# A change to a kernel

A Trainium2 kernel in Tile for eight cores. Each change is traced through the code before it is run; then its result is given, and at the end why.

## The inputs

From the reference program:

~~~python
kernel_name = 'mk_seq_preln_d1_jaxref_r8_926a77'
~~~

The reference program's inputs, by name, type and shape, before any split over the cores:

~~~text
L0_attn_hidden_states: bfloat16 [8, 512, 256]
L0_attn_wq: bfloat16 [256, 256]
L0_attn_wk: bfloat16 [256, 256]
L0_attn_wv: bfloat16 [256, 256]
L0_attn_wo: bfloat16 [256, 256]
L0_attn_rel_pos: bfloat16 [127, 8]
L0_ffn_w_gate_up: bfloat16 [2048, 256]
L0_ffn_w_proj: bfloat16 [256, 1024]
~~~

## The kernel

This version passes the check below.

~~~python
import math
import numpy as np
import ml_dtypes
import concourse.bass as bass
import concourse.tile as tile
from concourse import mybir
F32 = mybir.dt.float32
BF16 = mybir.dt.bfloat16
ALU = mybir.AluOpType
ACT = mybir.ActivationFunctionType
AX = mybir.AxisListType
ENG = mybir.EngineType
S = 512
D = 256
NH = 32
HD = 8
NJ = 8
SQ8 = math.sqrt(8.0)
KAPPA = 2.4
BAND = 252
ND = 4
NB = 4
GROUP = [list(range(8))]
def input_shard_spec():
    ax = ("core_a", "core_b", "hbm")
    return {
        "L0_attn_hidden_states": (ax, None, None),
        "L0_ffn_w_gate_up": (ax, None),
        "L0_ffn_w_proj": (None, ax),
    }
def _constants():
    q = np.arange(512)
    par = (np.arange(128) // 32) % 2
    kc = np.zeros((128, 512), np.float32)
    sm = np.zeros((16, 642), np.float32)
    for g in range(4):
        kc[32 * g + 8:32 * g + 16] = -2.0
        kc[32 * g + 16:32 * g + 24] = 1.0
        for r in range(2):
            for c in range(4):
                kc[32 * g + 24 + 4 * r + c] = (q // 128) == c
    for kind in range(2):
        for r in range(2):
            for c in range(4):
                p = 8 * kind + 4 * r + c
                for g in range(4):
                    sm[p, 32 * g + 24 + 4 * r + c] = 1.0
                sm[p, 128:640] = (q > c * 128 + 189) if kind == 0 else (q < c * 128 - 62)
                sm[p, 640] = float(r == 1)
                sm[p, 641] = 1.0 if r == 0 else -1.0
    ea = np.zeros((128, 132), np.float32)
    ea[:, 0:128] = np.eye(128)
    ea[:, 128] = np.where((np.arange(128) % 32) // 8 == 1, 0.0, -3e38)
    ea[:, 129] = par == 0
    ea[:, 130] = par == 1
    j = np.arange(380)
    sel = np.zeros((128, 380), np.float32)
    sel[np.clip(252 - j, 0, 126), j] = 1.0
    eb = np.concatenate([sel, np.eye(128)[::-1]], axis=1)
    k2 = np.stack([kc * (par == 0)[:, None], kc * (par == 1)[:, None]], axis=1)
    bf = ml_dtypes.bfloat16
    return sm.astype(bf), ea.astype(bf), eb.astype(bf), kc.astype(bf), k2.astype(bf)
def kernel(tc, ins, outs):
    nc = tc.nc
    V, A, T, G = nc.vector, nc.scalar, nc.tensor, nc.gpsimd
    x_in = ins["L0_attn_hidden_states"]
    out = outs[0]
    sm_np, ea_np, eb_np, kc_np, k2_np = _constants()
    sm_d = nc.inline_tensor(sm_np, name="csm")
    ea_d = nc.inline_tensor(ea_np, name="cea")
    eb_d = nc.inline_tensor(eb_np, name="ceb")
    kc_d = nc.inline_tensor(kc_np, name="ckc")
    k2_d = nc.inline_tensor(k2_np, name="ck2")
    scr_k = nc.dram_tensor("scr_k", [128, S], BF16)
    scr_q = nc.dram_tensor("scr_q", [4, 128, S], BF16)
    brow_d = nc.dram_tensor("brow_scratch", [1, 384], BF16)
    with (
        tc.sbuf_pool(name="persist", bufs=1) as pp,
        tc.sbuf_pool(name="work", bufs=2) as wk,
        tc.sbuf_pool(name="epool", bufs=28) as ep,
        tc.psum_pool(name="ps_s", bufs=2) as ps,
        tc.psum_pool(name="ps_v", bufs=1) as pv,
        tc.psum_pool(name="ps_m", bufs=3) as pm,
        tc.manual_schedule(engines={ENG.PE, ENG.DVE, ENG.Activation, ENG.Pool, ENG.SP}),
    ):
        x = pp.tile([128, 4, D], BF16, name="x")
        wraw = {}
        def load_x(h):
            nc.sync.dma_start(out=x[:, 2 * h:2 * h + 2, :],
                              in_=x_in[0, 256 * h:256 * h + 256, :].rearrange("(t p) d -> p t d", p=128))
        def load_w(n, e):
            wraw[n] = pp.tile([128, 2, D], BF16, name="raw_" + n)
            e.dma_start(out=wraw[n][:], in_=ins["L0_attn_" + n][:, :].rearrange("(c p) d -> p c d", p=128))
        ea = pp.tile([128, 132], BF16, name="ea")
        eb = pp.tile([128, 508], BF16, name="eb")
        kconst = pp.tile([128, S], BF16, name="kconst")
        sm = pp.tile([16, 642], BF16, name="sm")
        rp = pp.tile([127, HD], BF16, name="rp")
        rp16 = pp.tile([16, HD], BF16, name="rp16")
        rpa = ins["L0_attn_rel_pos"][:, :]
        load_w("wk", nc.scalar)
        nc.scalar.dma_start(out=ea[:], in_=ea_d[:, :])
        load_x(0)
        load_w("wq", nc.sync)
        load_x(1)
        nc.sync.dma_start(out=rp16[:], in_=bass.AP(rpa.tensor, 0, [[126 * HD, 2], [0, 8], [1, HD]]))
        nc.sync.dma_start(out=sm[:], in_=sm_d[:, :])
        nc.sync.dma_start(out=kconst[:], in_=kc_d[:, :])
        nc.sync.dma_start(out=rp[:], in_=rpa)
        nc.sync.dma_start(out=eb[:], in_=eb_d[:, :])
        load_w("wv", nc.sync)
        load_w("wo", nc.sync)
        wg = pp.tile([128, 2, D], BF16, name="wg")
        nc.sync.dma_start(out=wg[:], in_=ins["L0_ffn_w_gate_up"][:, :].rearrange("(c p) d -> p c d", p=128))
        wpj = pp.tile([128, 2, 128], BF16, name="wpj")
        nc.sync.dma_start(out=wpj[:], in_=ins["L0_ffn_w_proj"][:, :].rearrange("(c p) d -> p c d", p=128))
        ident = ea[:, 0:128]
        flip = eb[:, 380:508]
        wz = pp.tile([128, 512], BF16, name="wz")
        V.memset(wz[:], 0.0)
        def warm(n, cols=512):
            p = pv.tile([128, 512], F32, name="v")
            for _ in range(n):
                T.matmul(p[:, 0:cols], wz[:, 0:128], wz[:, 0:cols], start=True, stop=True)
        wqT = pp.tile([128, 2, ND, 4, 32], BF16, name="wqT")
        wkT = pp.tile([128, 2, ND, 4, 32], BF16, name="wkT")
        V.memset(wkT[:].bitcast(F32), 0.0)
        V.memset(wqT[:].bitcast(F32), 0.0)
        neghalf = pp.tile([128, 4], F32, name="neghalf")
        G.memset(neghalf[:], -0.5)
        half = pp.tile([128, 2], F32, name="half")
        G.memset(half[:], 0.5)
        erow = pp.tile([1, 384], BF16, name="erow")
        G.memset(erow[:], 0.0)
        vaug = pp.tile([128, 4, NH, 32], BF16, name="vaug")
        ones = pp.tile([128, 1], BF16, name="ones")
        def ln_stats(src, n, pre):
            st = wk.tile([128, n, 6], F32, name=pre + "st")
            mv = wk.tile([128, n, 2], F32, name=pre + "mv")
            ve = wk.tile([128, n], F32, name=pre + "ve")
            for t in range(n):
                V.bn_stats(out=st[:, t, :], in_=src[:, t, :])
            for t in range(n):
                V.bn_aggr(out=mv[:, t, :], in_=st[:, t, :])
            V.tensor_scalar(out=ve[:], in0=mv[:, :, 1], scalar1=1e-5, scalar2=None, op0=ALU.add)
            return mv, ve
        def ln_pow(ve, n, pre):
            rs = wk.tile([128, n], F32, name=pre + "rs")
            G.tensor_tensor(out=rs[:], in0=ve[:], in1=neghalf[:, 0:n], op=ALU.pow)
            return rs
        def ln_norm(src, n, dst, mv, rs):
            for t in range(n):
                V.tensor_scalar(out=dst[:, t, :], in0=src[:, t, :], scalar1=mv[:, t, 0:1],
                                scalar2=rs[:, t:t + 1], op0=ALU.subtract, op1=ALU.mult)
        def wtr(src):
            p = pm.tile([128, 2, D], BF16, name="m")
            for c in range(2):
                for o in range(2):
                    T.transpose(p[:, c, o * 128:(o + 1) * 128], src[:, o, c * 128:(c + 1) * 128], ident)
            return p
        def pad_copy(p, dst, o):
            A.copy(out=dst[:, :, :, :, o:o + 8].rearrange("p c j g d -> p c (j g) d"),
                   in_=p[:, :, 0:32 * ND].rearrange("p c (n d) -> p c n d", d=8))
        warm(6)
        xn = pp.tile([128, 4, D], BF16, name="xn")
        xnT = pp.tile([128, 2, S], BF16, name="xnT")
        sqs = wk.tile([128, 2, D], F32, name="sqs")
        kn = pp.tile([128, 2], F32, name="kn")
        for c in range(2):
            A.activation(out=sqs[:, c, :], in_=wraw["wk"][:, c, :], func=ACT.Square, accum_out=kn[:, c:c + 1])
        mv0, ve0 = ln_stats(x[:, 0:2, :], 2, "a")
        rs0 = ln_pow(ve0, 2, "a")
        G.tensor_tensor(out=kn[:], in0=kn[:], in1=half[:], op=ALU.pow)
        lm = pp.tile([128, 3], F32, name="lm")
        V.tensor_copy(out=lm[:], in_=ea[:, 128:131])
        lim = lm[:, 0:1]
        fr = pp.tile([16, 1], F32, name="fr")
        V.tensor_reduce(out=fr[:], in_=rp16[:], axis=AX.X, op=ALU.add)
        V.tensor_scalar(out=fr[:], in0=fr[:], scalar1=SQ8 / HD, scalar2=None, op0=ALU.mult)
        fh = pp.tile([16, 1], BF16, name="fh")
        V.tensor_copy(out=fh[:], in_=fr[:])
        ln_norm(x[:, 0:2, :], 2, xn[:, 0:2, :], mv0, rs0)
        fb = pp.tile([16, 1], F32, name="fb")
        V.tensor_tensor(out=fb[:], in0=fh[:], in1=sm[:, 641:642], op=ALU.mult)
        wqs = pp.tile([128, 2, D], BF16, name="raw_wqs")
        for c in range(2):
            V.tensor_scalar(out=wqs[:, c, :], in0=wraw["wq"][:, c, :], scalar1=kn[:, c:c + 1], scalar2=KAPPA,
                            op0=ALU.mult, op1=ALU.mult)
        fs = pp.tile([16, 1], F32, name="fs")
        V.scalar_tensor_tensor(out=fs[:], in0=sm[:, 640:641], scalar=fr[:], in1=fb[:], op0=ALU.mult, op1=ALU.add)
        dense = pp.tile([128, 3, 2, 128], BF16, name="dense")
        pwk = wtr(wraw["wk"])
        pad_copy(pwk, wkT, 0)
        pwq = wtr(wraw["wq"])
        pad_copy(pwq, wqT, 0)
        A.copy(out=dense[:, 0], in_=pwk[:, :, 128:256])
        A.copy(out=dense[:, 1], in_=pwq[:, :, 128:256])
        warm(2)
        xp0 = ps.tile([128, 2, 256], BF16, name="s")
        for t in range(2):
            for c in range(2):
                T.transpose(xp0[:, c, t * 128:(t + 1) * 128], xn[:, t, c * 128:(c + 1) * 128], ident)
        V.tensor_copy(out=xnT[:, :, 0:256], in_=xp0[:])
        selT = pp.tile([16, 128], BF16, name="selT")
        V.tensor_scalar(out=selT[:], in0=sm[:, 0:128], scalar1=fs[:], scalar2=None, op0=ALU.mult)
        r = pp.tile([127, 1], F32, name="r")
        V.tensor_reduce(out=r[:], in_=rp[:], axis=AX.X, op=ALU.add)
        st1 = wk.tile([128, 2, 6], F32, name="st1")
        V.bn_stats(out=st1[:, 0, :], in_=x[:, 2, :])
        rh = pp.tile([127, 2], BF16, name="rh")
        V.tensor_copy(out=rh[:, 0:1], in_=r[:])
        warm(1, 256)
        pwqs = wtr(wqs)
        qconst = pp.tile([128, S], BF16, name="qconst")
        pqc = ps.tile([128, S], F32, name="s")
        T.matmul(pqc[:], selT[:], sm[:, 128:640], start=True, stop=True)
        pad_copy(pwqs, wqT, 8)
        pad_copy(pwqs, wqT, 16)
        A.copy(out=qconst[:], in_=pqc[:])
        warm(1, 256)
        G.memset(vaug[:].rearrange("p t h d -> p (t h d)").bitcast(F32), 0.0)
        G.memset(vaug[:, :, :, 8:9], 1.0)
        G.memset(ones[:], 1.0)
        qa = [pp.tile([128, S], BF16, name=f"qa{j}") for j in range(ND)]
        qall = pp.tile([128, NJ - ND, S], BF16, name="qall")
        ka = [pp.tile([128, 2, S], BF16, name=f"ka{j}") for j in range(ND)]
        kd2 = pp.tile([128, 2, NJ - ND, S], BF16, name="kd2")
        qd = pp.tile([128, 4, S], BF16, name="qd")
        def qa_of(j):
            return qa[j] if j < ND else qall[:, j - ND, :]
        def ka_of(j, par):
            return ka[j][:, par, :] if j < ND else kd2[:, par, j - ND, :]
        def proj_mm(j, isq, lo, n):
            w = (wqT if isq else wkT)
            p = pm.tile([128, n], F32, name="m")
            for c in range(2):
                T.matmul(p[:], w[:, c, j, :, :].rearrange("p g d -> p (g d)"), xnT[:, c, lo:lo + n],
                         start=(c == 0), stop=(c == 1))
            return p
        def proj_ev(p, j, isq, lo, n):
            if isq:
                V.scalar_tensor_tensor(out=qa[j][:, lo:lo + n], in0=p[:], scalar=lim, in1=qconst[:, lo:lo + n],
                                       op0=ALU.max, op1=ALU.add)
            else:
                kt = wk.tile([128, n], BF16, name="kt")
                V.tensor_tensor(out=kt[:], in0=p[:], in1=kconst[:, lo:lo + n], op=ALU.add)
                for par in range(2):
                    if j < 2:
                        V.tensor_scalar(out=ka[j][:, par, lo:lo + n], in0=kt[:], scalar1=lm[:, 1 + par:2 + par],
                                        scalar2=None, op0=ALU.mult)
                    else:
                        G.tensor_tensor(out=ka[j][:, par, lo:lo + n], in0=kt[:],
                                        in1=ea[:, 129 + par:130 + par].broadcast_to([128, n]), op=ALU.mult)
        band = pp.tile([128, BAND], BF16, name="band")
        wvT = pp.tile([128, 2, D], BF16, name="wvT")
        woT = pp.tile([128, 2, D], BF16, name="woT")
        ctxn = pp.tile([128, 4, D], BF16, name="ctxn")
        rcs = pp.tile([128, 4, NJ, 4, 1], F32, name="rcs")
        h1 = pp.tile([128, 4, D], F32, name="h1")
        wall = pp.tile([128, 8, 768], BF16, name="wall")
        class Grp:
            pass
        units, glist = [], []
        order = [(0, 256, 0), (256, 256, 0), (0, 256, 1)]
        order += [(128 * b, 128, j) for b in range(NB) for j in range(2 if b < 2 else 1, NJ)]
        for q0, Q, j in order:
            g = Grp()
            g.q0, g.Q, g.j, g.es, g.units = q0, Q, j, {}, []
            g.done = q0 // 128 if j == NJ - 1 else None
            nch = 512 // Q
            for cp in range(4 // nch):
                for gp in range(2):
                    g.units.append(len(units))
                    units.append((g, gp, [cp * nch + k for k in range(nch)]))
            glist.append(g)
        NU = len(units)
        stiles = {}
        def qk(u, dummy=0):
            g, gp, cs = units[u]
            sp = ps.tile([128, 2, len(cs), g.Q], F32, name="s")
            if dummy:
                spf = sp[:].rearrange("p a b q -> p (a b q)")
                T.matmul(spf[:, 0:dummy], wz[:, 0:128], wz[:, 0:dummy], start=True, stop=True)
            for ci, c in enumerate(cs):
                for gg in range(2):
                    T.matmul(sp[:, gg, ci, :], ka_of(g.j, gp)[64 * gg:64 * gg + 64, c * 128:(c + 1) * 128],
                             qa_of(g.j)[64 * gg:64 * gg + 64, g.q0:g.q0 + g.Q], start=True, stop=True,
                             tile_position=(64 * gg, 0))
            stiles[u] = sp
        def expu(u):
            g, gp, cs = units[u]
            e = ep.tile([128, 2, len(cs), g.Q], BF16, name="e")
            A.activation(out=e[:], in_=stiles.pop(u)[:], func=ACT.Exp, scale=1.0 / SQ8)
            for ci, c in enumerate(cs):
                g.es[gp, c] = (e, ci)
        def bandu(u):
            g, gp, cs = units[u]
            e = g.es[gp, cs[0]][0]
            for ci, c in enumerate(cs):
                lo, hi = max(g.q0, c * 128 - 62), min(g.q0 + g.Q, c * 128 + 190)
                if lo < hi:
                    xo = lo - (c * 128 - 62)
                    ee = e[:, :, ci, lo - g.q0:hi - g.q0]
                    eng = G if hi - lo < 100 else V
                    eng.tensor_tensor(out=ee, in0=ee, in1=band[:, None, xo:xo + hi - lo].broadcast_to([128, 2, hi - lo]),
                                      op=ALU.mult)
        def pvc(g, c):
            if c == 0:
                g.po = pv.tile([128, g.Q], F32, name="v")
            for hh in range(4):
                e, ci = g.es[hh % 2, c]
                T.matmul(g.po[32 * hh:32 * hh + 32, :], vaug[:, c, 4 * g.j + hh, :], e[:, hh // 2, ci, :],
                         start=(c == 0), stop=(c == 3), tile_position=(0, 32 * hh))
            if c == 3:
                g.cu = wk.tile([128, g.Q], BF16, name="cu")
                V.tensor_copy(out=g.cu[:], in_=g.po[:])
        def ctx_t(g):
            ntt = g.Q // 128
            g.pt = pm.tile([128, ntt, 4, 32], BF16, name="m")
            for t in range(ntt):
                T.transpose(g.pt[:, t, :, :].rearrange("p g d -> p (g d)"), g.cu[:, t * 128:(t + 1) * 128], ident)
        def ctx_n(g):
            ntt, t0 = g.Q // 128, g.q0 // 128
            rc = rcs[:, t0:t0 + ntt, g.j, :, :]
            V.reciprocal(out=rc, in_=g.pt[:, :, :, 8:9])
            V.tensor_tensor(out=ctxn[:, t0:t0 + ntt, g.j * 32:(g.j + 1) * 32].rearrange("p t (g d) -> p t g d", g=4),
                            in0=g.pt[:, :, :, 0:8], in1=rc.broadcast_to([128, ntt, 4, 8]), op=ALU.mult)
        def scr_rows(t, off):
            return bass.AP(t, off * S, [[32 * S, 16], [S, 8], [1, S]])
        def dense_mm(i):
            p = pm.tile([128, S], F32, name="m")
            for c in range(2):
                T.matmul(p[:], dense[:, i, c, :], xnT[:, c, :], start=(c == 0), stop=(c == 1))
            return p
        def dense_ev(p, i):
            V.tensor_copy(out=qd[:, i, :], in_=p[:])
            if i == 0:
                nc.sync.dma_start(out=scr_k[:, :], in_=qd[:, 0, :])
                for h in range(4):
                    nc.sync.dma_start(out=kd2[32 * h:32 * h + 8, h % 2, :, :],
                                      in_=bass.AP(scr_k, h * 8 * S, [[S, 8], [32 * S, 4], [1, S]]))
                return
            nc.sync.dma_start(out=scr_rows(scr_q, 0 if i == 1 else 16), in_=qd[:, i, :])
            if i == 2:
                V.tensor_scalar(out=qd[:, 3, :], in0=qd[:, 2, :], scalar1=0.0, scalar2=None, op0=ALU.max)
                nc.sync.dma_start(out=scr_rows(scr_q, 8), in_=qd[:, 3, :])
                nc.sync.dma_start(out=qall[:], in_=bass.AP(scr_q, 0, [[S, 128], [128 * S, 4], [1, S]]))
        def qkproj():
            nc.sync.dma_start(out=bass.AP(scr_q, 24 * S, [[S, 8], [32 * S, 16], [1, S]]),
                              in_=qconst[24:32, None, :].broadcast_to([8, 16, S]))
            for par in range(2):
                nc.sync.dma_start(out=kd2[:, par, :, :], in_=bass.AP(k2_d, par * S, [[2 * S, 128], [0, 4], [1, S]]))
            steps = [("d", j, isq) for j in range(1, ND - 1) for isq in (False, True)]
            steps += [("x", 1, 0), ("x", 2, 0), ("x", 0, 0), ("d", ND - 1, False), ("d", ND - 1, True)]
            ev = None
            for kind, a_, b_ in steps + [(None, 0, 0)]:
                if ev:
                    ev()
                if kind == "d":
                    ev = (lambda p, j, q: lambda: proj_ev(p, j, q, 0, 512))(proj_mm(a_, b_, 0, 512), a_, b_)
                elif kind == "x":
                    ev = (lambda p, i: lambda: dense_ev(p, i))(dense_mm(a_), a_)
                yield 1024
        def vproj():
            ev = None
            for t in range(5):
                if ev:
                    A.copy(out=vaug[:, t - 1, :, 0:8], in_=ev[:].rearrange("p (h d) -> p h d", d=8))
                if t < 4:
                    ev = pm.tile([128, D], F32, name="m")
                    for c in range(2):
                        T.matmul(ev[:], xnT[:, c, t * 128:(t + 1) * 128], wvT[:, c, :], start=(c == 0), stop=(c == 1))
                    yield 512
            yield 0
        def ffn_weights():
            q_ = {}
            for nm, src, n in (("g", wg, 512), ("p", wpj, 256)):
                ng = n // 64
                w3 = src[:].rearrange("p c (g e) -> p (c g) e", e=64)
                sm_ = wk.tile([128, ng], F32, name="qsm")
                V.tensor_reduce(out=sm_[:], in_=w3, axis=AX.X, op=ALU.add, apply_absolute_value=True)
                yield 0
                sc = wk.tile([128, ng], BF16, name="qsc")
                V.tensor_scalar(out=sc[:], in0=sm_[:], scalar1=1.0 / 64, scalar2=None, op0=ALU.mult)
                V.tensor_scalar(out=sc[:], in0=sc[:], scalar1=1e-8, scalar2=None, op0=ALU.max)
                hp = wk.tile([128, ng], F32, name="qhp")
                V.tensor_scalar(out=hp[:], in0=sc[:], scalar1=0.5, scalar2=None, op0=ALU.mult)
                hn = wk.tile([128, ng], F32, name="qhn")
                V.tensor_scalar(out=hn[:], in0=sc[:], scalar1=-0.5, scalar2=None, op0=ALU.mult)
                yield 0
                ma = wk.tile([128, ng, 64], BF16, name="qma")
                mb = wk.tile([128, ng, 64], BF16, name="qmb")
                bc = lambda t: t[:].rearrange("p (g o) -> p g o", o=1).broadcast_to([128, ng, 64])
                V.tensor_tensor(out=ma[:], in0=w3, in1=bc(hp), op=ALU.is_gt)
                yield 0
                V.tensor_tensor(out=mb[:], in0=w3, in1=bc(hn), op=ALU.is_lt)
                yield 0
                G.tensor_tensor(out=ma[:], in0=ma[:], in1=mb[:], op=ALU.subtract)
                yield 0
                G.tensor_tensor(out=ma[:], in0=ma[:], in1=bc(sc), op=ALU.mult)
                yield 0
                G.tensor_tensor(out=mb[:], in0=ma[:], in1=w3, op=ALU.subtract)
                yield 0
                wq = wk.tile([128, ng, 64], BF16, name="qw" + nm)
                G.tensor_tensor(out=wq[:], in0=w3, in1=mb[:], op=ALU.add)
                yield 0
                q_[nm] = wq[:].rearrange("p g e -> p (g e)")
            yield 0
            yield 0
            pk = pp.tile([128, 768], BF16, name="pk")
            p = pm.tile([128, 768], BF16, name="m")
            for c in range(2):
                for o in range(2):
                    T.transpose(p[:, c * 256 + o * 128:c * 256 + (o + 1) * 128],
                                q_["g"][:, o * 256 + c * 128:o * 256 + (c + 1) * 128], ident)
            for o in range(2):
                T.transpose(p[:, 512 + o * 128:512 + (o + 1) * 128], q_["p"][:, o * 128:(o + 1) * 128], ident)
            yield 768
            V.tensor_copy(out=pk[:], in_=p[:])
            with tc.collective(replica_groups=GROUP, shared_outs=[wall[:]], sems=1) as cc:
                (recv,) = cc.sems
                inc = cc.remote_dma_broadcast_einops(wall[:], pk[:], remote_sem=recv, repeat="R p f -> S p R f")
                cc.wait_inc(recv, inc, acquire=[wall[:]])
            yield 0
            p = wtr(wraw["wo"])
            yield 512
            V.tensor_copy(out=woT[:], in_=p[:])
            yield 0
        def post(b):
            last = b == NB - 1
            cT = wk.tile([128, 2, 128], BF16, name="cT")
            p = pm.tile([128, 2, 128], BF16, name="m")
            for c in range(2):
                T.transpose(p[:, c, :], ctxn[:, b, c * 128:(c + 1) * 128], ident)
            yield 256
            V.tensor_copy(out=cT[:], in_=p[:])
            yield 0
            ao = pm.tile([128, D], F32, name="m")
            for c in range(2):
                T.matmul(ao[:], cT[:, c, :], woT[:, c, :], start=(c == 0), stop=(c == 1))
            yield 512
            hh = h1[:, b:b + 1, :]
            V.tensor_tensor(out=h1[:, b, :], in0=ao[:], in1=x[:, b, :], op=ALU.add)
            mv, ve = ln_stats(hh, 1, "b")
            rs = ln_pow(ve, 1, "b")
            yield 0
            yield 0
            hn = wk.tile([128, 1, D], BF16, name="hn")
            ln_norm(hh, 1, hn, mv, rs)
            yield 0
            hnT = wk.tile([128, 2, 128], BF16, name="hnT")
            p = pm.tile([128, 2, 128], BF16, name="m")
            for c in range(2):
                T.transpose(p[:, c, :], hn[:, 0, c * 128:(c + 1) * 128], ident)
            yield 256
            V.tensor_copy(out=hnT[:], in_=p[:])
            yield 0
            hT = wk.tile([128, 8, 128], BF16, name="hT")
            hs = wk.tile([128, 8, 128], BF16, name="hs")
            def act(i, gu):
                a = wk.tile([128, 2, 128], F32, name="aa")
                if last:
                    A.activation(out=a[:], in_=gu[:, :, 0, :], func=ACT.Silu)
                else:
                    th = wk.tile([128, 2, 128], F32, name="th")
                    A.activation(out=th[:], in_=gu[:, :, 0, :], func=ACT.Tanh, scale=0.5)
                    V.scalar_tensor_tensor(out=a[:], in0=th[:], scalar=1.0, in1=gu[:, :, 0, :], op0=ALU.add, op1=ALU.mult)
                h2 = hT[:, 2 * i:2 * i + 2, :]
                V.tensor_tensor(out=h2, in0=a[:], in1=gu[:, :, 1, :], op=ALU.mult)
                if last:
                    A.activation(out=hs[:, 2 * i:2 * i + 2, :], in_=h2, func=ACT.Square)
                else:
                    G.tensor_tensor(out=hs[:, 2 * i:2 * i + 2, :], in0=h2, in1=h2, op=ALU.mult)
            prev = None
            for i in range(5):
                if i < 4:
                    gu = pm.tile([128, 2, 2, 128], F32, name="m")
                    for k in range(2):
                        for u in range(2):
                            for c in range(2):
                                T.matmul(gu[:, k, u, :], wall[:, u * 4 + i, c * 256 + k * 128:c * 256 + k * 128 + 128],
                                         hnT[:, c, :], start=(c == 0), stop=(c == 1))
                if i:
                    act(i - 1, prev)
                prev = gu
                if i < 4:
                    yield 1024
            yield 0
            ss = pm.tile([128, 1], F32, name="m")
            yp = pm.tile([128, D], F32, name="m")
            for i in range(8):
                T.matmul(yp[:], hT[:, i, :], wall[:, i, 512:768], start=(i == 0), stop=(i == 7))
                if i == 3:
                    yield 1024
            for i in range(8):
                T.matmul(ss[:], hs[:, i, :], ones[:], start=(i == 0), stop=(i == 7))
            yield 1024
            ms = wk.tile([128, 1], F32, name="ms")
            V.tensor_scalar(out=ms[:], in0=ss[:], scalar1=1.0 / 1024,
                            scalar2=(1 if last else 4) * 1.1920929e-07, op0=ALU.mult, op1=ALU.add)
            rs = wk.tile([128, 1], F32, name="rs2")
            G.tensor_tensor(out=rs[:], in0=ms[:], in1=neghalf[:, 0:1], op=ALU.pow)
            yield 0
            res = pp.tile([128, D], BF16, name=f"res{b}")
            V.scalar_tensor_tensor(out=res[:], in0=yp[:], scalar=rs[:], in1=h1[:, b, :], op0=ALU.mult, op1=ALU.add)
            ga = pp.tile([128, 8, D], BF16, name=f"ga{b}")
            with tc.collective(replica_groups=GROUP, shared_outs=[ga[:]], sems=1) as cc:
                (recv,) = cc.sems
                inc = cc.remote_dma_broadcast_einops(ga[:], res[:], remote_sem=recv, repeat="R p f -> S p R f")
                cc.wait_inc(recv, inc, acquire=[ga[:]])
            nc.sync.dma_start(out=out[:, b * 128:(b + 1) * 128, :].rearrange("r p d -> p r d"), in_=ga[:])
            yield 0
        pk0 = proj_mm(0, False, 0, 256)
        proj_ev(pk0, 0, False, 0, 256)
        A.copy(out=dense[:, 2], in_=pwqs[:, :, 128:256])
        warm(2, 256)
        pq0 = proj_mm(0, True, 0, 256)
        V.tensor_tensor(out=rh[:, 1:2], in0=r[:], in1=rh[:, 0:1], op=ALU.subtract)
        V.bn_stats(out=st1[:, 1, :], in_=x[:, 3, :])
        mv1 = wk.tile([128, 2, 2], F32, name="mv1")
        for t in range(2):
            V.bn_aggr(out=mv1[:, t, :], in_=st1[:, t, :])
        ve1 = wk.tile([128, 2], F32, name="ve1")
        V.tensor_scalar(out=ve1[:], in0=mv1[:, :, 1], scalar1=1e-5, scalar2=None, op0=ALU.add)
        proj_ev(pq0, 0, True, 0, 256)
        rs1 = ln_pow(ve1, 2, "c")
        rrow = pm.tile([1, 380], F32, name="m")
        for i in range(2):
            T.matmul(rrow[:], rh[:, i:i + 1], eb[0:127, 0:380], start=(i == 0), stop=(i == 1))
        A.activation(out=erow[:, 0:380], in_=rrow[:], func=ACT.Exp, scale=1.0 / HD)
        nc.sync.dma_start(out=brow_d[:, :], in_=erow[:])
        bandr = pp.tile([128, BAND], BF16, name="bandr")
        nc.sync.dma_start(out=bandr[:], in_=bass.AP(brow_d, 0, [[1, 128], [1, BAND]]))
        warm(2, 256)
        qk(0)
        qk(1)
        ln_norm(x[:, 2:4, :], 2, xn[:, 2:4, :], mv1, rs1)
        pwv = wtr(wraw["wv"])
        xp1 = pm.tile([128, 2, 256], BF16, name="m")
        for t in range(2):
            for c in range(2):
                T.transpose(xp1[:, c, t * 128:(t + 1) * 128], xn[:, 2 + t, c * 128:(c + 1) * 128], ident)
        V.tensor_copy(out=xnT[:, :, 256:512], in_=xp1[:])
        pk1 = proj_mm(0, False, 256, 256)
        proj_ev(pk1, 0, False, 256, 256)
        pq1 = proj_mm(0, True, 256, 256)
        V.tensor_copy(out=wvT[:], in_=pwv[:])
        proj_ev(pq1, 0, True, 256, 256)
        def band_b():
            bandp = pm.tile([128, BAND], F32, name="m")
            T.matmul(bandp[:], flip, bandr[:], start=True, stop=True)
            V.tensor_copy(out=band[:], in_=bandp[:])
        def pull(gens):
            n = 0
            while gens:
                try:
                    n += next(gens[0])
                    return n
                except StopIteration:
                    gens.pop(0)
            return n
        fa, fb_, posts = [qkproj()], [], []
        sched = {}
        def at(u, fn):
            sched.setdefault(u, []).append(fn)
        def finish_group(u, g):
            pvc(g, 3)
            at(u + 1, lambda: ctx_t(g))
            at(u + 2, lambda: ctx_n(g))
            if g.done is not None:
                at(u + 3, lambda: posts.append(post(g.done)))
        steps = []
        for g in glist:
            if g.Q == 256:
                steps.append((g.units[1], lambda u, g=g: (pvc(g, 0), pvc(g, 1))))
                steps.append((g.units[3], lambda u, g=g: (pvc(g, 2), finish_group(u, g))))
            else:
                steps.append((g.units[1], lambda u, g=g: (pvc(g, 0), pvc(g, 1), pvc(g, 2), finish_group(u, g))))
        banded = {}
        bq = u = acc = 0
        BSTART = 4
        VREADY = 9
        lastpv = -1
        while u < NU or steps or any(k >= u for k in sched):
            cols = 0
            if u < NU:
                expu(u)
            if u == NU - 1:
                dum = wk.tile([128, 1], F32, name="dum")
                A.activation(out=dum[:], in_=neghalf[:, 0:1], func=ACT.Silu)
            if u == BSTART:
                band_b()
            quota = 0 if u < BSTART else (1 if u < 8 else 2)
            while quota and bq < min(u, NU):
                bandu(bq)
                banded[bq] = u
                bq += 1
                quota -= 1
            did_pv = False
            if steps and u >= VREADY and banded.get(steps[0][0], u) <= u - 2 and (lastpv < u - 1 or len(steps) * 2 > NU - u):
                steps.pop(0)[1](u)
                did_pv = True
                lastpv = u
            for fn in sched.pop(u, []):
                fn()
            cols += pull(fa)
            if u < 3:
                cols += pull(fa)
            if u == 3:
                fb_ += [vproj(), ffn_weights()]
            cols += pull(fb_)
            cols += pull(posts)
            if not did_pv:
                cols += pull(posts)
            acc = min(acc - 150 + cols, 400)
            if u + 2 < NU:
                d = 0
                if acc < -200:
                    d = min(512, -acc // 64 * 64)
                    acc += d
                qk(u + 2, d)
            u += 1
        while fa or fb_ or posts:
            pull(fa)
            pull(fb_)
            pull(posts)
~~~

## The check

Each version is built for the chip and then run in the instruction-level simulator with its race detector on. The run must end, and the outputs must be finite and agree with the reference within bounds. A version can fail by a data race, a semaphore race, a deadlock, NaN or inf, wrong values, a read of memory that it has not written, or a refusal by the build. The simulator fills memory that was never written with NaN and refuses most reads of bytes that still belong to an earlier tile. Tile gives a tile its slot at its first write; tiles of one tag take their slots in the order in which the code first writes them, while other ready work may be reordered; a deadlock over slots is found when the kernel is built.

## Change 1, to the kernel above

~~~diff
--- before.py
+++ after.py
@@ -206,9 +206,15 @@
         r = pp.tile([127, 1], F32, name="r")
         V.tensor_reduce(out=r[:], in_=rp[:], axis=AX.X, op=ALU.add)
         st1 = wk.tile([128, 2, 6], F32, name="st1")
-        V.bn_stats(out=st1[:, 0, :], in_=x[:, 2, :])
+        for t in range(2):
+            V.bn_stats(out=st1[:, t, :], in_=x[:, 2 + t, :])
+        mv1 = wk.tile([128, 2, 2], F32, name="mv1")
+        for t in range(2):
+            V.bn_aggr(out=mv1[:, t, :], in_=st1[:, t, :])
         rh = pp.tile([127, 2], BF16, name="rh")
         V.tensor_copy(out=rh[:, 0:1], in_=r[:])
+        ve1 = wk.tile([128, 2], F32, name="ve1")
+        V.tensor_scalar(out=ve1[:], in0=mv1[:, :, 1], scalar1=1e-5, scalar2=None, op0=ALU.add)
         warm(1, 256)
         pwqs = wtr(wqs)
         qconst = pp.tile([128, S], BF16, name="qconst")
@@ -219,6 +225,7 @@
         A.copy(out=qconst[:], in_=pqc[:])
         warm(1, 256)
         G.memset(vaug[:].rearrange("p t h d -> p (t h d)").bitcast(F32), 0.0)
+        rs1 = ln_pow(ve1, 2, "c")
         G.memset(vaug[:, :, :, 8:9], 1.0)
         G.memset(ones[:], 1.0)
         qa = [pp.tile([128, S], BF16, name=f"qa{j}") for j in range(ND)]
@@ -239,18 +246,9 @@
             return p
         def proj_ev(p, j, isq, lo, n):
             if isq:
-                V.scalar_tensor_tensor(out=qa[j][:, lo:lo + n], in0=p[:], scalar=lim, in1=qconst[:, lo:lo + n],
-                                       op0=ALU.max, op1=ALU.add)
+                q_ev(p, j, lo, n)
             else:
-                kt = wk.tile([128, n], BF16, name="kt")
-                V.tensor_tensor(out=kt[:], in0=p[:], in1=kconst[:, lo:lo + n], op=ALU.add)
-                for par in range(2):
-                    if j < 2:
-                        V.tensor_scalar(out=ka[j][:, par, lo:lo + n], in0=kt[:], scalar1=lm[:, 1 + par:2 + par],
-                                        scalar2=None, op0=ALU.mult)
-                    else:
-                        G.tensor_tensor(out=ka[j][:, par, lo:lo + n], in0=kt[:],
-                                        in1=ea[:, 129 + par:130 + par].broadcast_to([128, n]), op=ALU.mult)
+                k_masks(k_ev(p, j, lo, n), j, lo, n)
         band = pp.tile([128, BAND], BF16, name="band")
         wvT = pp.tile([128, 2, D], BF16, name="wvT")
         woT = pp.tile([128, 2, D], BF16, name="woT")
@@ -301,7 +299,7 @@
                 if lo < hi:
                     xo = lo - (c * 128 - 62)
                     ee = e[:, :, ci, lo - g.q0:hi - g.q0]
-                    eng = G if hi - lo < 100 else V
+                    eng = G if hi - lo < 100 and u >= 26 and (u + c) % 2 == 0 else V
                     eng.tensor_tensor(out=ee, in0=ee, in1=band[:, None, xo:xo + hi - lo].broadcast_to([128, 2, hi - lo]),
                                       op=ALU.mult)
         def pvc(g, c):
@@ -365,7 +363,7 @@
             ev = None
             for t in range(5):
                 if ev:
-                    A.copy(out=vaug[:, t - 1, :, 0:8], in_=ev[:].rearrange("p (h d) -> p h d", d=8))
+                    V.tensor_copy(out=vaug[:, t - 1, :, 0:8], in_=ev[:].rearrange("p (h d) -> p h d", d=8))
                 if t < 4:
                     ev = pm.tile([128, D], F32, name="m")
                     for c in range(2):
@@ -432,12 +430,16 @@
             p = pm.tile([128, 2, 128], BF16, name="m")
             for c in range(2):
                 T.transpose(p[:, c, :], ctxn[:, b, c * 128:(c + 1) * 128], ident)
+            if last:
+                warm(1)
             yield 256
             V.tensor_copy(out=cT[:], in_=p[:])
             yield 0
             ao = pm.tile([128, D], F32, name="m")
             for c in range(2):
                 T.matmul(ao[:], cT[:, c, :], woT[:, c, :], start=(c == 0), stop=(c == 1))
+            if last:
+                warm(5)
             yield 512
             hh = h1[:, b:b + 1, :]
             V.tensor_tensor(out=h1[:, b, :], in0=ao[:], in1=x[:, b, :], op=ALU.add)
@@ -452,6 +454,8 @@
             p = pm.tile([128, 2, 128], BF16, name="m")
             for c in range(2):
                 T.transpose(p[:, c, :], hn[:, 0, c * 128:(c + 1) * 128], ident)
+            if last:
+                warm(1)
             yield 256
             V.tensor_copy(out=hnT[:], in_=p[:])
             yield 0
@@ -467,14 +471,12 @@
                     V.scalar_tensor_tensor(out=a[:], in0=th[:], scalar=1.0, in1=gu[:, :, 0, :], op0=ALU.add, op1=ALU.mult)
                 h2 = hT[:, 2 * i:2 * i + 2, :]
                 V.tensor_tensor(out=h2, in0=a[:], in1=gu[:, :, 1, :], op=ALU.mult)
-                if last:
-                    A.activation(out=hs[:, 2 * i:2 * i + 2, :], in_=h2, func=ACT.Square)
-                else:
+                if not last:
                     G.tensor_tensor(out=hs[:, 2 * i:2 * i + 2, :], in0=h2, in1=h2, op=ALU.mult)
             prev = None
             for i in range(5):
                 if i < 4:
-                    gu = pm.tile([128, 2, 2, 128], F32, name="m")
+                    gu = (ps if last and i > 1 else pm).tile([128, 2, 2, 128], F32, name="s" if last and i > 1 else "m")
                     for k in range(2):
                         for u in range(2):
                             for c in range(2):
@@ -486,6 +488,9 @@
                 if i < 4:
                     yield 1024
             yield 0
+            if last:
+                for i in range(4):
+                    A.activation(out=hs[:, 2 * i:2 * i + 2, :], in_=hT[:, 2 * i:2 * i + 2, :], func=ACT.Square)
             ss = pm.tile([128, 1], F32, name="m")
             yp = pm.tile([128, D], F32, name="m")
             for i in range(8):
@@ -510,20 +515,38 @@
                 cc.wait_inc(recv, inc, acquire=[ga[:]])
             nc.sync.dma_start(out=out[:, b * 128:(b + 1) * 128, :].rearrange("r p d -> p r d"), in_=ga[:])
             yield 0
+        def k_masks(kt, j, lo, n):
+            for par in range(2):
+                if j < 2:
+                    V.tensor_scalar(out=ka[j][:, par, lo:lo + n], in0=kt[:], scalar1=lm[:, 1 + par:2 + par],
+                                    scalar2=None, op0=ALU.mult)
+                else:
+                    G.tensor_tensor(out=ka[j][:, par, lo:lo + n], in0=kt[:],
+                                    in1=ea[:, 129 + par:130 + par].broadcast_to([128, n]), op=ALU.mult)
+        def k_ev(p, j, lo, n):
+            kt = wk.tile([128, n], BF16, name="kt")
+            V.tensor_tensor(out=kt[:], in0=p[:], in1=kconst[:, lo:lo + n], op=ALU.add)
+            return kt
+        def q_ev(p, j, lo, n):
+            V.scalar_tensor_tensor(out=qa[j][:, lo:lo + n], in0=p[:], scalar=lim, in1=qconst[:, lo:lo + n],
+                                   op0=ALU.max, op1=ALU.add)
         pk0 = proj_mm(0, False, 0, 256)
-        proj_ev(pk0, 0, False, 0, 256)
+        kt0 = k_ev(pk0, 0, 0, 256)
         A.copy(out=dense[:, 2], in_=pwqs[:, :, 128:256])
         warm(2, 256)
         pq0 = proj_mm(0, True, 0, 256)
+        q_ev(pq0, 0, 0, 256)
+        k_masks(kt0, 0, 0, 256)
         V.tensor_tensor(out=rh[:, 1:2], in0=r[:], in1=rh[:, 0:1], op=ALU.subtract)
-        V.bn_stats(out=st1[:, 1, :], in_=x[:, 3, :])
-        mv1 = wk.tile([128, 2, 2], F32, name="mv1")
+        ln_norm(x[:, 2:4, :], 2, xn[:, 2:4, :], mv1, rs1)
+        warm(3, 256)
+        qk(0)
+        qk(1)
+        xp1 = pm.tile([128, 2, 256], BF16, name="m")
         for t in range(2):
-            V.bn_aggr(out=mv1[:, t, :], in_=st1[:, t, :])
-        ve1 = wk.tile([128, 2], F32, name="ve1")
-        V.tensor_scalar(out=ve1[:], in0=mv1[:, :, 1], scalar1=1e-5, scalar2=None, op0=ALU.add)
-        proj_ev(pq0, 0, True, 0, 256)
-        rs1 = ln_pow(ve1, 2, "c")
+            for c in range(2):
+                T.transpose(xp1[:, c, t * 128:(t + 1) * 128], xn[:, 2 + t, c * 128:(c + 1) * 128], ident)
+        V.tensor_copy(out=xnT[:, :, 256:512], in_=xp1[:])
         rrow = pm.tile([1, 380], F32, name="m")
         for i in range(2):
             T.matmul(rrow[:], rh[:, i:i + 1], eb[0:127, 0:380], start=(i == 0), stop=(i == 1))
@@ -531,21 +554,14 @@
         nc.sync.dma_start(out=brow_d[:, :], in_=erow[:])
         bandr = pp.tile([128, BAND], BF16, name="bandr")
         nc.sync.dma_start(out=bandr[:], in_=bass.AP(brow_d, 0, [[1, 128], [1, BAND]]))
-        warm(2, 256)
-        qk(0)
-        qk(1)
-        ln_norm(x[:, 2:4, :], 2, xn[:, 2:4, :], mv1, rs1)
-        pwv = wtr(wraw["wv"])
-        xp1 = pm.tile([128, 2, 256], BF16, name="m")
-        for t in range(2):
-            for c in range(2):
-                T.transpose(xp1[:, c, t * 128:(t + 1) * 128], xn[:, 2 + t, c * 128:(c + 1) * 128], ident)
-        V.tensor_copy(out=xnT[:, :, 256:512], in_=xp1[:])
         pk1 = proj_mm(0, False, 256, 256)
-        proj_ev(pk1, 0, False, 256, 256)
+        kt1 = k_ev(pk1, 0, 256, 256)
         pq1 = proj_mm(0, True, 256, 256)
-        V.tensor_copy(out=wvT[:], in_=pwv[:])
-        proj_ev(pq1, 0, True, 256, 256)
+        k_masks(kt1, 0, 256, 256)
+        q_ev(pq1, 0, 256, 256)
+        def wv_t():
+            pwv = wtr(wraw["wv"])
+            V.tensor_copy(out=wvT[:], in_=pwv[:])
         def band_b():
             bandp = pm.tile([128, BAND], F32, name="m")
             T.matmul(bandp[:], flip, bandr[:], start=True, stop=True)
@@ -566,9 +582,7 @@
         def finish_group(u, g):
             pvc(g, 3)
             at(u + 1, lambda: ctx_t(g))
-            at(u + 2, lambda: ctx_n(g))
-            if g.done is not None:
-                at(u + 3, lambda: posts.append(post(g.done)))
+            at(u + 2, lambda: (ctx_n(g), g.done is not None and posts.append(post(g.done))))
         steps = []
         for g in glist:
             if g.Q == 256:
@@ -597,23 +611,25 @@
                 bq += 1
                 quota -= 1
             did_pv = False
-            if steps and u >= VREADY and banded.get(steps[0][0], u) <= u - 2 and (lastpv < u - 1 or len(steps) * 2 > NU - u):
+            if steps and u >= VREADY and banded.get(steps[0][0], u) <= u - (2 if u < NU else 0) and (lastpv < u - 1 or len(steps) * 2 > NU - u):
                 steps.pop(0)[1](u)
                 did_pv = True
                 lastpv = u
             for fn in sched.pop(u, []):
                 fn()
+            if u < 3:
+                qk(u + 2)
             cols += pull(fa)
-            if u < 3:
-                cols += pull(fa)
-            if u == 3:
+            if u == 2:
+                wv_t()
+            if u == 4:
                 fb_ += [vproj(), ffn_weights()]
             cols += pull(fb_)
             cols += pull(posts)
             if not did_pv:
                 cols += pull(posts)
             acc = min(acc - 150 + cols, 400)
-            if u + 2 < NU:
+            if 3 <= u and u + 2 < NU:
                 d = 0
                 if acc < -200:
                     d = min(512, -acc // 64 * 64)
~~~

### Trace

1. The diff, in its order.
- `st1`, `mv1`, `ve1` (pool `wk`) move up on VectorE. `rs1 = ln_pow(...)` moves up on GpSimd, after the first `vaug` memset.
- `proj_ev` is split into `k_ev`, `k_masks`, `q_ev`, defined just before `pk0`.
- `bandu`: the engine choice becomes G only when `u >= 26` and `(u + c) % 2 == 0`.
- `vproj`: the copy into `vaug` moves from ScalarE to VectorE.
- `post(last)`: `warm` calls (PSUM tag "v"), `gu` for i = 2, 3 in tag "s" of `ps`, four Squares into `hs` after the loop.
- Prologue: the `qk(0)`, `qk(1)`, `xp1`, `rrow`, `pk1`, `pq1` order changes. The `wvT` transpose becomes `wv_t()`.
- `finish_group`: `post` is appended at u+2, formerly u+3.
- Loop: the step lag is 0 once u >= NU, `qk(u + 2)` comes early for u < 3, there is one `pull(fa)` per u, `wv_t` runs at u == 2, and `fb_` is filled at u == 4, formerly 3.

2. Early statistics. `bn_stats` on `x[:, 2 + t, :]` needs `load_x(1)`, whose DMA is issued at the top. `rs1` reads `ve1`, written earlier in VectorE order, and `neghalf`, set by an earlier `G.memset`. Each read has an earlier writer, so this closes.

3. New names. `proj_ev` looks up `q_ev` and `k_ev` when called. Its calls now come only from `qkproj`, first pulled in the loop, after the definitions. Closed.

4. Prologue slots of "m" (3 slots): `pwk`, `pwq`, `pwqs`, `pk0`, `pq0`, `xp1`, `rrow`, `pk1`, `pq1`. Each fourth tile reuses one whose last reader is already issued: `pk0` follows the copy to `dense[:, 0]`, `pq0` the copy to `dense[:, 1]`, `xp1` the copy to `dense[:, 2]`, and `rrow` follows `k_ev(pk0...)`. `qk(0)` and `qk(1)` cover c = 0, 1 with q 0:256, so they read only columns 0:256 of `ka[0]` and `qa[0]`, written by `k_masks(kt0, ...)` and `q_ev(pq0, ...)`. Closed.

5. Does one `pull(fa)` per u write the operands in time? Pull 1 is at u=0. `ka[1]` is written at u=1, `qa[1]` at u=2, `ka[2]` at u=3, `qa[2]` at u=4, the dense parts at u=5 to 7, `ka[3]` at u=8, `qa[3]` at u=9. Unit 8 (j=1) is issued by `qk(8)` at u=6, unit 12 (j=2) at u=10, unit 14 (j=3) at u=12, unit 16 (j=4) at u=14. All come later. Closed.

6. Is `vaug` complete at `VREADY = 9`? `vproj` now starts at u=4. Copies for t = 0, 1, 2, 3 come at u = 5, 6, 7, 8. The first `pvc` is at u=9, and `wvT` is written at u=2. Closed with no spare trip.

7. The lag change: `banded.get(steps[0][0], u) <= u - 0` is true even for an absent key. Unit counts: 3 groups × 4 units + 26 groups × 2 = 64 = NU. Steps: 6 + 26 = 32. Band times: units 0 to 3 at u=4 to 7; 4, 5 at 8; 6, 7 at 9; 8, 9 at 10; then `bq < min(u, NU)` holds it to one per trip, unit n at u = n+1. Unit 63 is banded at u=64, before the step test in that trip. No key is absent then. Closed.

8. When does the first `post` start? Step 11 is group (q0=0, j=7), units 22 and 23. Pops: units 1, 3, 5, 7, 9, 11 at u = 9 to 14 (at u=14, 12 <= 12). Unit 13 is banded at 14, so it pops at 16; then 15 at 18, 17 at 20, 19 at 22, 21 at 24, 23 at 26. So `finish_group(26, g)` runs: `ctx_t` at 27, `ctx_n` and `posts.append(post(0))` at 28.

9. Pulls of `post(0)`. At u=28 unit 25 (banded at 26) pops, `did_pv` is true, and one pull runs: the `ctxn` transposes. At u=29 unit 27 (banded at 28) fails `28 <= 27`, `did_pv` is false, and two pulls run. The first is `V.tensor_copy(out=cT[:], in_=p[:])`. The second is `T.matmul(ao[:], cT[:, c, :], woT[:, c, :], ...)`. So `woT` is read at u=29.

10. Who writes `woT`, and when? Only the end of `ffn_weights`: `V.tensor_copy(out=woT[:], in_=p[:])`. `vproj` yields 5 times, u=4 to 8. At u=9 it stops and `pull` goes straight on to yield 1 of `ffn_weights`, so yield n falls at u = 8+n. Yields per matrix: after `sm_`, `hn`, `ma`, `mb`, subtract, mult, subtract, add: 8. Two matrices: 16. The two bare yields: 17, 18. Transposes: 19 (u=27). `pk` copy and collective: 20 (u=28). `wtr(wraw["wo"])`: 21 (u=29). Copy to `woT`: 22 (u=30).

11. Check the count against the earlier kernel: `fb_` filled at u=3 puts yield 22 at u=29, and `post(0)` appended at 29 does pulls 1 and 2 there and pull 3 at u=30. The write preceded the read by one trip. Two shifts of one trip each (filling later, appending earlier) turn this into read at 29, write at 30.

12. Can scheduling repair the order? All five engines are in `manual_schedule`, and dependencies follow the order of the code: the matmul at u=29 has no earlier writer of `woT` to wait for, and the later copy can only become a write after a read. `woT` has its own tag in `pp` with `bufs=1`, and no other line writes it. The first `ao` matmul therefore reads bytes of a tile that has not been written.

13. Remaining places, briefly. `wall` is written by the collective at u=28 and read later by the `gu` matmuls. In `post(3)` all "s" tiles have had their Exp and all `po` tiles their copy, so `warm` and the `ps` tiles find free slots. `hs` is fully written by four Squares before `ss` reads it, and the Trainium skill puts cheap functions as filler in every table set. The bands move only between GpSimd and VectorE with SBUF operands. The `vaug` copy is VectorE reading PSUM and writing bf16 to SBUF, which the PSUM rules allow.

14. Weighing: steps 9 and 10 give a fixed order at build time, the same on every schedule: `woT` is read one trip before its only write. Nothing else found fails. The forecast is a read of unwritten memory; NaN in the output would be its consequence, and a refusal over a tile without a slot is a less likely form of the same fault.

Verdict before the run: it reads memory that it has not written, or goes out of bounds (chance of passing: 4 in 100).

### Result

The version read memory that it had not written, or went out of bounds.

~~~text
concourse.bass_interp.WorkerFailure: Worker process crashed during simulation: 1 (exit code 1), 2 (exit code 1), 3 (exit code 1), 4 (exit code 1), 5 (exit code 1), 6 (exit code 1), 7 (exit code 1), 8 (exit code 1)
Worker 1 raised RuntimeError: Attempt to read data for sbuf tensor woT_266 (id: 63) accessed memory that's uninitialized
(The other workers' errors are in this exception's `raised`, and on stderr.)
~~~

## Trying a fix

Steps 10 and 11 found it: the `woT_266` of worker 1's message is `woT`, read by `post(0)` at u=29 and written at u=30. Filling `fb_` at u=3 again moves yield 22 to 29, where `pull(fb_)` precedes `pull(posts)`; the earlier append at u+2 stays.

~~~diff
--- before.py
+++ after.py
@@ -623,5 +623,5 @@
             if u == 2:
                 wv_t()
-            if u == 4:
+            if u == 3:
                 fb_ += [vproj(), ffn_weights()]
             cols += pull(fb_)
~~~

The copy into `woT` now stands in trip 29 before the `ao` matmul, with no spare trip. `wv_t` at u=2 still precedes `vproj`. At u=4 the live "m" tiles are one from `qkproj`, one from `vproj` and `bandp`: three slots. At u=29, `ao` follows the `woT` and `cT` copies, so a slot is free. The remaining risk is a second fault that the early stop hid, in the tail of `post(3)` or the moved prologue. Chance of passing: 88 in 100.

The patched version passed the check.

The run confirms that yield 22 at u=29 comes early enough and that nothing hidden behind the stop fails the check; the patched version was not run on a chip. The patch cures the fault: the copy now precedes the read in the code. It gives up one line of the change, the later filling of `fb_`, and leaves no spare trip. Appending `post` at u+3 instead would also put the write first (counted from the code, not run): `ao` would move to u=30, after that trip's `pull(fb_)`.

## Why change 1 failed

The rule holds with `manual_schedule` or without it, since dependencies follow the order of the code: the order in which the generators emit is all that places the write of `woT` before its read, and a read emitted first has no earlier writer to wait for. Before the change, a distance of one trip protected these lines.

A chip would be harmed too (not run): `ao` for block 0 would use whatever that SBUF held, and enter `h1`.

The trace in hindsight. Steps 8 to 11 decided the case, and their counts agree when recounted, as do step 7's 64 units and 32 steps: unit 23 is popped at 26.

One remark in step 6 is false, though its closing holds: "Closed with no spare trip". The `pvc` calls at u=9 read c = 0 and 1, copied at u=5 and 6; c = 3, copied at u=8, is first read at u=10.

Step 13 rested on a guess where it let "cheap functions" cover Square. It did not need it: by the Trainium skill's page "ScalarE: Activation LUTs", a pass of the compiler back end puts a table load before every activation that needs one. The result settles step 14's doubt: the build accepted the kernel and the simulator stopped it at the read, before any NaN. The patched version keeps the changes that steps 2 to 5 and 7 closed, and starts `vproj` one trip earlier than step 6 counted.

To carry over. When a change delays filling a generator queue or advances its consumer, count the yields of both by trip and compare the write's trip with the first read's; here one trip of slack was spent twice.
